# A change to a kernel

A Trainium2 kernel in raw Bass. Each change is traced through the code before it is run; then its result is given, and at the end why.

## The inputs

From the reference program:

~~~python
kernel_name = 'mk_sandwich_d1_jaxref_r4_2e9ffb'
_drawn_inputs = setup_inputs
def setup_inputs(seed: int=0):
    np.random.seed(seed)
    _w = jnp.asarray
    def _L0_attn_setup():
        import math
        import jax, jax.numpy as jnp
        import numpy as np
        N_HEADS = 16
        D_EMBED = 256
        key = jax.random.key(seed)
        ks = jax.random.split(key, 5)
        b, l, d = (2, 512, D_EMBED)
        return {'x': jax.random.normal(ks[0], (b, l, d), dtype=jnp.float32), 'w_in': jax.random.normal(ks[1], (3 * d, d), dtype=jnp.float32) * 0.02, 'b_in': jax.random.normal(ks[2], (3 * d,), dtype=jnp.float32) * 0.02, 'w_out': jax.random.normal(ks[3], (d, d), dtype=jnp.float32) * 0.02, 'b_out': jax.random.normal(ks[4], (d,), dtype=jnp.float32) * 0.02}
    _L0_attn_in = _L0_attn_setup()
    def _L0_ffn_setup():
        import jax, jax.numpy as jnp
        import numpy as np
        B, S, D, F, E, R = (4, 512, 256, 1024, 8, 4)
        key = jax.random.key(seed)
        ks = jax.random.split(key, 8)
        s_in = 1.0 / np.sqrt(D)
        s_ff = 1.0 / np.sqrt(F)
        return {'hidden_states': jax.random.normal(ks[0], (B, S, D), jnp.float32), 'gate_W': jax.random.normal(ks[1], (E, D), jnp.float32) * s_in, 'gate_b': jnp.zeros((E,), jnp.float32), 'wi_W': jax.random.normal(ks[2], (F, D), jnp.float32) * s_in, 'wi_b': jnp.zeros((F,), jnp.float32), 'wo_W': jax.random.normal(ks[3], (D, F), jnp.float32) * s_ff, 'wo_b': jnp.zeros((D,), jnp.float32), 'lora_A': jax.random.normal(ks[4], (E, R, D), jnp.float32) * s_in, 'lora_B': jax.random.normal(ks[5], (E, F, R), jnp.float32) * 0.02}
    _L0_ffn_in = _L0_ffn_setup()
    _d = {'L0_attn_x': _L0_attn_in['x'], 'L0_attn_w_in': _L0_attn_in['w_in'], 'L0_attn_b_in': _L0_attn_in['b_in'], 'L0_attn_w_out': _L0_attn_in['w_out'], 'L0_attn_b_out': _L0_attn_in['b_out'], 'L0_ffn_gate_W': _L0_ffn_in['gate_W'], 'L0_ffn_gate_b': _L0_ffn_in['gate_b'], 'L0_ffn_wi_W': _L0_ffn_in['wi_W'], 'L0_ffn_wi_b': _L0_ffn_in['wi_b'], 'L0_ffn_wo_W': _L0_ffn_in['wo_W'], 'L0_ffn_wo_b': _L0_ffn_in['wo_b'], 'L0_ffn_lora_A': _L0_ffn_in['lora_A'], 'L0_ffn_lora_B': _L0_ffn_in['lora_B']}
    _x0 = _d['L0_attn_x']
    _d['L0_attn_x'] = jax.random.normal(jax.random.fold_in(jax.random.key(seed), 1), (8, 512, 256), dtype=_x0.dtype)
    del _x0
    return _d
def setup_inputs(seed=0):
    import zlib
    import numpy as np
    out = dict(_drawn_inputs(seed))
    spreads = {'L0_ffn_gate_b': (0.0, 0.1), 'L0_ffn_wi_b': (0.0, 0.1), 'L0_ffn_wo_b': (0.0, 0.1)}
    factors = {}
    for name, (base, spread) in spreads.items():
        noise = np.random.default_rng([zlib.crc32(name.encode()), seed]).standard_normal(out[name].shape)
        drawn = base * np.exp(spread * noise) if base else spread * noise
        out[name] = jnp.asarray(drawn.astype(out[name].dtype))
    for name, factor in factors.items():
        out[name] = (out[name] * factor).astype(out[name].dtype)
    return out
~~~

## The kernel

This version passes the check below. Parts that the changes do not touch are left out, as marked.

~~~python
from contextlib import ExitStack
import numpy as np
import concourse.bass as bass
from concourse import mybir
F32 = mybir.dt.float32
F32R = mybir.dt.float32r
BF16 = mybir.dt.bfloat16
ALU = mybir.AluOpType
ACT = mybir.ActivationFunctionType
AX_X = mybir.AxisListType.X
B, L, D, H, F, E, R = 8, 512, 256, 16, 1024, 8, 4
NT = L // 128
EPS = 1e-5
PIECES = 5
XB = 4
PAIRS = 32
NS = 6
GATE_STEPS = 16
BV, BO, BW = slice(0, 256), slice(256, 512), slice(512, 768)
ALL, HALVES = (0, 1, 2, 3), ((0, 1), (2, 3))
def flat(ap):
    return ap.rearrange("p a b -> p (a b)")
def sandwich(nc, x, wqk, wv, bqk, wout, wgate, wi, lora, wib, wo, brows, bg, ident, out):
    with ExitStack() as ctx:
        def sb(name, shape, dt=F32):
            return ctx.enter_context(nc.sbuf_tensor(name, shape, dt))
        def sem(name):
            return ctx.enter_context(nc.semaphore(name))
        ps = [ctx.enter_context(nc.psum_tensor(f"ps{i}", [128, 512], F32)) for i in range(NS)]
        pu = [ctx.enter_context(nc.psum_tensor(f"pu{i}", [128, 512], F32)) for i in range(8 - NS)]
        xb = sb("xb", [128, XB, NT, D])
        xn = sb("xn", [128, NT, D])
        xnT = sb("xnT", [128, 2, 2, L], F32R)
        qk = sb("qk", [128, 4, 2, L], F32R)
        stack = sb("stack", [128, PIECES, 2, 2, L], F32R)
        vo = sb("vo", [128, 2, NT, D])
        oT = sb("oT", [128, 2, L])
        y = sb("y", [128, NT, D])
        y2 = sb("y2", [128, NT, D])
# ... lines 40 to 44 left out
        wi_r = sb("wi_r", [128, 2, 2, F], F32R)
        wo_r = sb("wo_r", [128, 2, 8, D], F32R)
        lb_r = sb("lb_r", [98, F], F32R)
        br_r = sb("br_r", [3, 768], BF16)
        wout_s = sb("wout_s", [128, 2, D])
        bqk_s = sb("bqk_s", [128, 4])
        wg_s = sb("wg_s", [128, 2, 40])
        bg_s = sb("bg_s", [40, 1])
        id_s = sb("id_s", [128, 128])
        ones_r = sb("ones_r", [3, 128], BF16)
        halves = sb("halves", [128, NT])
        w8 = sb("w8", [128, NT, E])
        nmax = sb("nmax", [128, 8])
# ... lines 58 to 70 left out
        wqk_st = flat(oT[:]).rearrange("p (c m) -> p c m", c=2)
        wv_st = y[:, 0:2, :]
        rows_st = flat(y2[0:1, 0:3, :])
        rest = y2[0:1, 3, :]
        rows23 = flat(vo[0:1, 0]).bitcast(BF16).rearrange("p (a b) -> p a b", a=2)
        wi_st = flat(vo[:, 1, :, :])
        wo_st = xb[:, 2:4].rearrange("p x t d -> p (x t d)").rearrange("p (f d) -> p f d", f=8)
        lst = flat(y2[0:98])
# ... lines 79 to 83 left out
        bg_loaded, wout_loaded, lora_loaded, rows_moved = sem("bg_l"), sem("wout_l"), sem("lora_l"), sem("rows_m")
        lora_moved = sem("lora_m")
        stacked = [sem(f"stacked{i}") for i in range(PIECES)]
        stored = [sem(f"stored{i}") for i in range(XB + 1)]
        const_set, rows_split = sem("const_set"), sem("rows_split")
        qk_split, v_split = sem("qk_split"), sem("v_split")
        late_high, late_low = sem("late_high"), sem("late_low")
        scored, maxed, exped = sem("scored"), sem("maxed"), sem("exped")
# ... lines 92 to 105 left out
        def tensor(e):
            turn = [0]
            def take(unit, signal, value):
                while turn[0] % len(banks) in filling:
                    turn[0] += 1
# ... lines 111 to 123 left out
            def pair(g):
                if g >= B * PAIRS:
                    return
                piece, t, c = g // 8, g % 8 // 2, g % 2
                if g % 8 == 0:
                    e.wait_ge(stacked[piece % PIECES], 128 * (piece // PIECES + 1))
                for p in range(2):
                    i = 2 * g + p
                    st = stack[64 * p:64 * p + 64, piece % PIECES]
                    if i >= NS:
                        e.wait_ge(exped, i - NS + 1)
                    e.matmul(ps[i % NS][:], st[:, 0, c, t * 128:(t + 1) * 128], st[:, 1, c, :], start=True,
                             stop=True).then_inc(scored, 1)
            def transposes(bank, src, c):
                for t in range(NT):
                    p = e.transpose(bank[:, t * 128:(t + 1) * 128], src[:, t, c * 128:(c + 1) * 128], id_s[:])
                return p
            def x_t(b, c):
                if here(b):
                    bank = banks[take(("xnT", b, c), xnT_low, 2 * b + c + 1)]
                    e.wait_ge(normed[0], 4 * b + 4)
                    transposes(bank, xn, c).then_inc(xnT_ps, 1)
            def q_k(b, m):
                if here(b):
                    bank = banks[take(("qk", b, m), qk_low, 4 * b + m + 1)]
                    if m == 0:
                        e.wait_ge(xnT_low, 2 * b + 2)
                    three(bank[:], lambda a, k: wqk_r[:, a, k, m * 128:(m + 1) * 128], lambda a, k: xnT[:, a, k, :],
                          (0, 1), True, True).then_inc(qk_ps, 1)
            def value(b, u):
                if here(b):
                    bank = banks[take(("v", b, u), v_here, 2 * b + u + 1)]
                    for k in range(2):
                        t = 2 * u + k
                        o = bank[:, k * 256:(k + 1) * 256]
                        three(o, lambda a, c: xnT[:, a, c, t * 128:(t + 1) * 128], lambda a, c: wv_r[:, a, c, :],
                              (0, 1), True, False)
                        p = e.matmul(o, ones_r[:], br_r[:, BV], start=False, stop=True)
                    p.then_inc(v_ps, 1)
            def o_t(b, c):
                if here(b):
                    bank = banks[take(("oT", b, c), oT_here, 2 * b + c + 1)]
                    e.wait_ge(scaled, 4 * b + 4)
                    transposes(bank, vo[:, b % 2], c).then_inc(oT_ps, 1)
            def project(b, u):
                if here(b):
                    bank = banks[take(("y", b, u), y_here, 2 * b + u + 1)]
                    e.wait_ge(oT_here, 2 * b + 2)
                    for k in range(2):
                        t = 2 * u + k
                        o = bank[:, k * 256:(k + 1) * 256]
                        for c in range(2):
                            e.matmul(o, oT[:, c, t * 128:(t + 1) * 128], wout_s[:, c, :], start=c == 0, stop=False)
                        p = e.matmul(o, ones_r[:], br_r[:, BO], start=False, stop=True)
                    p.then_inc(y_ps, 1)
            def y_t(b, c):
                if here(b):
                    bank = banks[take(("yT", b, c), yT_low, 2 * b + c + 1)]
                    e.wait_ge(normed[2], 4 * b + 4)
                    transposes(bank, y, c).then_inc(yT_ps, 1)
            def gate(b):
                if here(b):
                    bank = banks[take(("gate", b), gT_here, b + 1)]
                    e.wait_ge(yT_low, 2 * b + 2)
                    three(bank[0:40, :], lambda a, c: wg_r[:, a, c, :], lambda a, c: yT[:, a, c, :], (0, 1), True,
                          True).then_inc(gate_ps, 1)
            def gate_t(b):
                if here(b):
                    bank = banks[take(("gs", b), gated, GATE_STEPS * b + 1)]
                    e.wait_ge(gT_here, b + 1)
                    for t in range(NT):
                        p = e.transpose(bank[:, t * 40:(t + 1) * 40], gT[:, t * 128:(t + 1) * 128], id_s[0:40, 0:40])
                    p.then_inc(gs_ps, 1)
            def masked_t(b):
                if here(b):
                    bank = banks[take(("lt", b), lt_here, b + 1)]
                    e.wait_ge(gated, GATE_STEPS * b + GATE_STEPS)
                    for t in range(NT):
                        p = e.transpose(bank[0:98, t * 128:(t + 1) * 128], ms[:, t, :], id_s[:])
                    p.then_inc(lt_ps, 1)
            def f1(b, f):
                if here(b):
                    bank = banks[take(("f1", b, f), f1_low, 8 * b + f + 1)]
                    three(bank[:], lambda a, c: wi_r[:, a, c, f * 128:(f + 1) * 128], lambda a, c: yT[:, a, c, :],
                          (0, 1), True, False)
                    if f == 0:
                        e.wait_ge(lt_here, b + 1)
                    e.matmul(bank[:], lb_r[:, f * 128:(f + 1) * 128], lt_r[:], start=False, stop=True).then_inc(f1_ps, 1)
            def f2(b, t, part):
                if here(b):
                    u, k = divmod(t, 2)
# ... lines 215 to 228 left out
            e.wait_ge(qk_split, 5)
            q_k(0, 0), q_k(0, 1), q_k(0, 2), q_k(0, 3)
            e.wait_ge(v_split, 2)
            e.wait_ge(rows_moved, 32)
            e.wait_ge(const_set, 11)
            value(0, 0), value(0, 1)
            pair(0), pair(1)
            for b in range(B):
                def slot(s):
                    pair(PAIRS * b + s + 2)
                if b == 1:
                    e.wait_ge(wout_loaded, 16)
                    e.wait_ge(late_low, 11)
                    e.wait_ge(lora_moved, 16)
                slot(0), f1(b - 2, 5)
                slot(1), f1(b - 2, 6)
                slot(2), f1(b - 2, 7)
                slot(3), o_t(b - 1, 0)
                slot(4), o_t(b - 1, 1)
                slot(5), x_t(b + 1, 0)
                slot(6), project(b - 1, 0)
                slot(7), project(b - 1, 1)
                slot(8), x_t(b + 1, 1)
                slot(9), q_k(b + 1, 0)
                slot(10), q_k(b + 1, 1)
                slot(11), q_k(b + 1, 2)
                slot(12), q_k(b + 1, 3)
                slot(13), f2(b - 2, 0, 0)
                slot(14), f2(b - 2, 0, 1)
                slot(15), f2(b - 2, 1, 0)
                slot(16), f2(b - 2, 1, 1), y_t(b - 1, 0)
                slot(17)
                slot(18), y_t(b - 1, 1)
                slot(19), f2(b - 2, 2, 0)
                slot(20), gate(b - 1)
                slot(21), f2(b - 2, 2, 1)
                slot(22), gate_t(b - 1), f2(b - 2, 3, 0)
                slot(23), f2(b - 2, 3, 1)
                slot(24), value(b + 1, 0)
                slot(25), value(b + 1, 1)
                slot(26), masked_t(b - 1)
                slot(27), f1(b - 1, 0)
                slot(28), f1(b - 1, 1)
                slot(29), f1(b - 1, 2)
                slot(30), f1(b - 1, 3)
                slot(31), f1(b - 1, 4)
            b = B - 1
            f1(b - 1, 5), f1(b - 1, 6), f1(b - 1, 7)
            for bank in ps:
                held[len(banks)] = (exped, 2 * PAIRS * B)
                banks.append(bank)
# ... lines 280 to 289 left out
        def scalar(e):
            def pair(g):
                b, k = divmod(g, PAIRS)
                j, t, c = k // 8, k % 8 // 2, k % 2
                for p in range(2):
                    i = 2 * g + p
                    h = 8 * c + 2 * j + p
                    if b >= 2 and k == 0 and p == 0:
                        e.wait_ge(ratioed, 2 * (b - 2) + 2)
                    e.wait_ge(maxed, i + 1)
                    e.activation(ps[i % NS][:], ps[i % NS][:], ACT.Exp, bias=nmax[:, i % 8:i % 8 + 1],
                                 accum_out=ssum[:, b % 2, t, h:h + 1]).then_inc(exped, 1)
            def x_t(b, c):
                if here(b):
                    e.wait_ge(xnT_ps, 2 * b + c + 1)
                    e.activation(xnT[:, 0, c], bank_of["xnT", b, c][:], ACT.Copy).then_inc(xnT_high, 1)
            def q_k(b, m):
                if here(b):
                    if m == 0 and b:
                        for piece in range(4 * b - 4, 4 * b):
                            e.wait_ge(stacked[piece % PIECES], 128 * (piece // PIECES + 1))
                    e.wait_ge(qk_ps, 4 * b + m + 1)
                    e.activation(qk[:, m // 2 * 2, m % 2], bank_of["qk", b, m][:], ACT.Identity,
                                 bias=bqk_s[:, m:m + 1]).then_inc(qk_high, 1)
            def value(b, u):
                if here(b):
                    e.wait_ge(v_ps, 2 * b + u + 1)
                    e.activation(flat(vo[:, b % 2, 2 * u:2 * u + 2, :]), bank_of["v", b, u][:],
                                 ACT.Copy).then_inc(v_here, 1)
            def o_t(b, c):
                if here(b):
                    e.wait_ge(oT_ps, 2 * b + c + 1)
                    e.activation(oT[:, c, :], bank_of["oT", b, c][:], ACT.Copy).then_inc(oT_here, 1)
            def project(b, u):
                if here(b):
                    e.wait_ge(y_ps, 2 * b + u + 1)
                    e.activation(flat(y[:, 2 * u:2 * u + 2, :]), bank_of["y", b, u][:], ACT.Copy).then_inc(y_here, 1)
            def y_t(b, c):
                if here(b):
                    e.wait_ge(yT_ps, 2 * b + c + 1)
                    e.activation(yT[:, 0, c], bank_of["yT", b, c][:], ACT.Copy).then_inc(yT_high, 1)
            def gate(b):
                if here(b):
                    e.wait_ge(gate_ps, b + 1)
                    e.activation(gT, bank_of["gate", b][0:40, :], ACT.Identity, bias=bg_s[:, 0:1]).then_inc(gT_here, 1)
            def gate_exp(b):
                if here(b):
                    e.wait_ge(gated, GATE_STEPS * b + 3)
                    e.activation(g8[:, 1], g8[:, 0], ACT.Exp).then_inc(gate_exped, 1)
            def masked_t(b):
                if here(b):
                    e.wait_ge(lt_ps, b + 1)
                    e.activation(lt_r[:], bank_of["lt", b][0:98, :], ACT.Copy).then_inc(lt_here, 1)
            def f1(b, f):
                if here(b):
                    e.wait_ge(f1_ps, 8 * b + f + 1)
                    e.activation(inter[:, 0, f, :], bank_of["f1", b, f][:], ACT.Relu).then_inc(f1_high, 1)
            def f2(b, u):
                if here(b):
                    e.wait_ge(f2_ps, 2 * b + u + 1)
                    if b and u == 0:
                        e.wait_ge(added[3], 4 * b)
                    e.activation(flat(y2[:, 2 * u:2 * u + 2, :]), bank_of["f2", b, u][:], ACT.Copy).then_inc(y2_here, 1)
            def high(to, of, loaded, n):
                e.wait_ge(loaded, n)
                e.activation(to, of, ACT.Copy).then_inc(late_high, 1)
            def half(i):
                return slice(512 * i, 512 * i + 512)
# ... lines 358 to 360 left out
            e.wait_ge(bqk_loaded, 16)
            e.wait_ge(qk_split, 5)
            q_k(0, 0), q_k(0, 1), q_k(0, 2), q_k(0, 3)
            e.wait_ge(rows_moved, 32)
            value(0, 0), value(0, 1)
            for b in range(B):
                def slot(s):
                    pair(PAIRS * b + s)
                    if b == 0 and s == 0:
                        high(wg_r[:, 0], wg_s[:], wg_loaded, 16)
                    if b == 0 and 1 <= s < 5:
                        high(wo_r[:, 0, 2 * s - 2:2 * s], wo_st[:, 2 * s - 2:2 * s], wo_loaded, 16)
                    if b == 0 and 7 <= s < 9:
                        high(wi_r[:, 0, 1, half(s - 7)], wi_st[:, half(s - 7)], wi_loaded, 32)
                    if b == 0 and 15 <= s < 17:
                        high(lb_r[:, half(s - 15)], lst[:, half(s - 15)], lora_loaded, 32)
                if b == 1:
                    e.wait_ge(bg_loaded, 16)
                slot(0), f1(b - 2, 4)
                slot(1), f1(b - 2, 5)
                slot(2), f1(b - 2, 6)
                slot(3), f1(b - 2, 7)
                slot(4), o_t(b - 1, 0)
                slot(5), o_t(b - 1, 1)
                slot(6), x_t(b + 1, 0)
                slot(7), project(b - 1, 0)
                slot(8), project(b - 1, 1)
                slot(9), x_t(b + 1, 1)
                slot(10), q_k(b + 1, 0)
                slot(11), q_k(b + 1, 1)
                slot(12), q_k(b + 1, 2)
                slot(13), q_k(b + 1, 3)
                slot(14)
                slot(15)
                slot(16)
                slot(17), f2(b - 2, 0), y_t(b - 1, 0)
                slot(18)
                slot(19), y_t(b - 1, 1)
                slot(20)
                slot(21), gate(b - 1)
                slot(22)
                slot(23)
                slot(24), f2(b - 2, 1), gate_exp(b - 1)
                if b == 0:
                    e.wait_ge(late_low, 9)
                slot(25), value(b + 1, 0)
                slot(26), value(b + 1, 1)
                slot(27), masked_t(b - 1)
                slot(28), f1(b - 1, 0)
                slot(29), f1(b - 1, 1)
                slot(30), f1(b - 1, 2)
                slot(31), f1(b - 1, 3)
            b = B - 1
            for f in range(4, 8):
                f1(b - 1, f)
            o_t(b, 0), o_t(b, 1)
            project(b, 0), project(b, 1)
# ... lines 418 to 423 left out
        def vector(e):
            def pair(g):
                if g < B * PAIRS:
                    for i in (2 * g, 2 * g + 1):
                        e.wait_ge(scored, i + 1)
                        e.tensor_reduce(nmax[:, i % 8:i % 8 + 1], ps[i % NS][:], AX_X, ALU.max,
                                        negate=True).then_inc(maxed, 1)
            def low(to, bank, high, signal):
                e.tensor_tensor(to, bank[:], high.bitcast(F32), ALU.subtract).then_inc(signal, 1)
            def x_t(b, c):
                if here(b):
                    e.wait_ge(xnT_high, 2 * b + c + 1)
                    low(xnT[:, 1, c], bank_of["xnT", b, c], xnT[:, 0, c], xnT_low)
            def q_k(b, m):
                if here(b):
                    e.wait_ge(qk_high, 4 * b + m + 1)
                    e.scalar_tensor_tensor(qk[:, m // 2 * 2 + 1, m % 2], bank_of["qk", b, m][:], bqk_s[:, m:m + 1],
                                           qk[:, m // 2 * 2, m % 2].bitcast(F32), ALU.add,
                                           ALU.subtract).then_inc(qk_low, 1)
            def y_t(b, c):
                if here(b):
                    e.wait_ge(yT_high, 2 * b + c + 1)
                    low(yT[:, 1, c], bank_of["yT", b, c], yT[:, 0, c], yT_low)
            def f1(b, f):
                if here(b):
                    e.wait_ge(f1_high, 8 * b + f + 1)
                    e.scalar_tensor_tensor(inter[:, 1, f, :], bank_of["f1", b, f][:], 0.0,
                                           inter[:, 0, f, :].bitcast(F32), ALU.max, ALU.subtract).then_inc(f1_low, 1)
            def tile_stats(i, n, src, t):
                e.bn_stats(st6[n][:, t, :], src[:, t, :]).then_inc(stats[i], 1)
            def whole_stats(i, n, b, ts):
                e.wait_ge(stats[i], 8 * b + (4 if ts[0] else 0) + len(ts))
                for t in ts:
                    e.bn_aggr(mv[n][:, t, :], st6[n][:, t, :]).then_inc(stats[i], 1)
            def x_stats(b):
                if here(b):
                    e.wait_ge(x_loaded[b % XB], 16 * (b // XB + 1))
                    if b:
                        e.wait_ge(normed[0], 4 * b)
                    for t in ALL:
                        tile_stats(0, 0, xb[:, b % XB], t)
                    whole_stats(0, 0, b, ALL)
            def y_stats(b, ts=ALL):
                if here(b):
                    for t in ts:
                        if t % 2 == 0:
                            e.wait_ge(y_here, 2 * b + t // 2 + 1)
                        tile_stats(1, 1, y, t)
                    whole_stats(1, 1, b, ts)
            def sum_stats(b, ts=ALL):
                if here(b):
                    for t in ts:
                        e.wait_ge(added[1], 4 * b + t + 1)
                        tile_stats(2, 1, xb[:, b % XB], t)
                    whole_stats(2, 1, b, ts)
            def y2_stats(b, ts=ALL):
                if here(b):
                    for t in ts:
                        if t % 2 == 0:
                            e.wait_ge(y2_here, 2 * b + t // 2 + 1)
                        tile_stats(3, 2, y2, t)
                    whole_stats(3, 2, b, ts)
            def ratio(b):
                if here(b):
                    e.wait_ge(exped, 2 * PAIRS * (b + 1))
                    if b:
                        e.wait_ge(scaled, 4 * b)
                    e.reciprocal(srec[:], ssum[:, b % 2]).then_inc(ratioed, 1)
                    e.wait_ge(ratioed, 2 * b + 1)
                    e.tensor_tensor(sone[:], ssum[:, b % 2], srec[:], ALU.mult).then_inc(ratioed, 1)
            def wide(i):
                return g1[:, i, :].unsqueeze(2).to_broadcast([128, NT, E])
            def gate_1(b):
                if here(b):
                    n = GATE_STEPS * b
                    lg = gs[:, :, 0:8]
                    e.wait_ge(gs_ps, b + 1)
                    e.tensor_copy(flat(gs[:]), bank_of["gs", b][:, 0:160]).then_inc(gated, 1)
                    e.wait_ge(gated, n + 1)
                    e.tensor_reduce(g1[:, 0, :], lg, AX_X, ALU.max).then_inc(gated, 1)
                    e.wait_ge(gated, n + 2)
                    e.tensor_tensor(g8[:, 0], lg, wide(0), ALU.subtract).then_inc(gated, 1)
            def gate_2(b):
                if here(b):
                    n = GATE_STEPS * b
                    e.wait_ge(gate_exped, b + 1)
                    e.tensor_reduce(g1[:, 1, :], g8[:, 1], AX_X, ALU.add).then_inc(gated, 1)
                    e.wait_ge(gated, n + 4)
                    e.reciprocal(g1[:, 2, :], g1[:, 1, :]).then_inc(gated, 1)
                    e.wait_ge(gated, n + 5)
                    e.tensor_tensor(g8[:, 2], g8[:, 1], wide(2), ALU.mult).then_inc(gated, 1)
                    e.wait_ge(gated, n + 6)
                    e.tensor_reduce(g1[:, 3, :], g8[:, 2], AX_X, ALU.max).then_inc(gated, 1)
            def gate_3(b):
                if here(b):
                    n = GATE_STEPS * b
                    e.wait_ge(gated, n + 7)
                    e.tensor_tensor(g8[:, 3], g8[:, 2], wide(3), ALU.is_equal).then_inc(gated, 1)
                    e.wait_ge(gated, n + 8)
                    e.tensor_tensor(g8[:, 4], g8[:, 3], w8[:], ALU.mult).then_inc(gated, 1)
                    e.wait_ge(gated, n + 9)
                    e.tensor_reduce(g1[:, 4, :], g8[:, 4], AX_X, ALU.max).then_inc(gated, 1)
                    e.wait_ge(gated, n + 10)
                    e.tensor_tensor(g8[:, 5], g8[:, 4], wide(4), ALU.is_equal).then_inc(gated, 1)
            def gate_4(b):
                if here(b):
                    n = GATE_STEPS * b
                    mlf = ml[:].rearrange("p t e r -> p t (e r)")
                    e.wait_ge(gated, n + 11)
                    e.tensor_tensor(ml[:], gs[:, :, 8:40].rearrange("p t (e r) -> p t e r", e=E),
                                    g8[:, 5].unsqueeze(3).to_broadcast([128, NT, E, R]), ALU.mult).then_inc(gated, 1)
                    e.wait_ge(gated, n + 12)
                    e.tensor_copy(mh[:], mlf).then_inc(gated, 1)
                    if b:
                        e.wait_ge(lt_ps, b)
                    e.wait_ge(gated, n + 13)
                    for k in range(2):
                        e.tensor_copy(ms[:, :, 32 * k:32 * k + 32], mh[:].bitcast(F32)).then_inc(gated, 1)
                    e.tensor_tensor(ms[:, :, 64:96], mlf, mh[:].bitcast(F32), ALU.subtract).then_inc(gated, 1)
            def norm(i, n, dst, src, b, ts):
                e.wait_ge(rstd[i], 3 * b + 3 if ts[0] == 0 else 3 * b + 6)
                for t in ts:
# ... lines 546 to 551 left out
            def late(to, whole, high, n):
                e.wait_ge(late_high, n)
                e.tensor_tensor(to, whole, high.bitcast(F32), ALU.subtract).then_inc(late_low, 1)
            def half(i):
                return slice(512 * i, 512 * i + 512)
            x_stats(0)
            e.wait_ge(wqk_loaded, 16)
            for i, (lo, hi, k) in enumerate(((0, 256, 0.25), (256, 512, 1.0))):
                e.tensor_scalar(wqk_r[:, 0, :, lo:hi], wqk_st[:, :, lo:hi], k, None, ALU.mult).then_inc(qk_split, 1)
                e.wait_ge(qk_split, 2 * i + 1)
                e.scalar_tensor_tensor(wqk_r[:, 1, :, lo:hi], wqk_st[:, :, lo:hi], k,
                                       wqk_r[:, 0, :, lo:hi].bitcast(F32), ALU.mult, ALU.subtract).then_inc(qk_split, 1)
            e.wait_ge(bqk_loaded, 16)
            e.tensor_scalar(bqk_s[:, 0:2], bqk_s[:, 0:2], 0.25, None, ALU.mult).then_inc(qk_split, 1)
# ... lines 566 to 569 left out
            e.wait_ge(v_split, 1)
            e.tensor_tensor(wv_r[:, 1], wv_st, wv_r[:, 0].bitcast(F32), ALU.subtract).then_inc(v_split, 1)
            q_k(0, 0), q_k(0, 1), q_k(0, 2), q_k(0, 3)
            for i in range(2):
                late(wi_r[:, 1, 0, half(i)], wi_st[:, half(i)], wi_r[:, 0, 0, half(i)], i + 1)
            pair(0)
            for b in range(B):
                def slot(s):
# ... lines 578 to 586 left out
                    if b == 0 and s == 17:
                        e.wait_ge(late_high, 11)
                        e.tensor_tensor(rl, lst[96:97], lb_r[96:97].bitcast(F32), ALU.subtract).then_inc(late_low, 1)
                    if b == 0 and s == 18:
                        e.tensor_tensor(lb_r[32:64], lst[32:64], lb_r[32:64].bitcast(F32),
                                        ALU.subtract).then_inc(late_low, 1)
                f1(b - 2, 3), slot(0), ratio(b - 1)
                f1(b - 2, 4), slot(1), x_stats(b + 1)
                f1(b - 2, 5), slot(2)
                f1(b - 2, 6), slot(3)
                f1(b - 2, 7), slot(4)
                slot(5)
                slot(6)
                x_t(b + 1, 0), slot(7)
                slot(8), y_stats(b - 1)
                slot(9)
                x_t(b + 1, 1), slot(10)
                q_k(b + 1, 0), slot(11)
                q_k(b + 1, 1), slot(12)
                q_k(b + 1, 2), slot(13), sum_stats(b - 1)
                q_k(b + 1, 3), slot(14)
                slot(15)
                slot(16)
                slot(17)
                y_t(b - 1, 0), slot(18)
                slot(19)
                y_t(b - 1, 1), slot(20)
                slot(21)
                slot(22)
                slot(23), gate_1(b - 1)
                slot(24)
                gate_2(b - 1), slot(25), gate_3(b - 1)
                gate_4(b - 1), slot(26), y2_stats(b - 2)
                slot(27)
                slot(28)
                f1(b - 1, 0), slot(29)
                f1(b - 1, 1), slot(30)
                f1(b - 1, 2), slot(31)
            b = B - 1
            f1(b - 1, 3)
            ratio(b)
            for f in range(4, 8):
                f1(b - 1, f)
            y_stats(b, HALVES[0]), y_stats(b, HALVES[1])
            for ts in HALVES:
# ... lines 632 to 643 left out
        def pool(e):
            def spread(i, n, b, ts=ALL):
# ... lines 646 to 652 left out
                return k + 3
            def norm(i, n, dst, src, b):
                e.wait_ge(rstd[i], spread(i, n, b))
                for t in ALL:
# ... lines 657 to 662 left out
            def x_norm(b):
                if here(b):
                    if b:
                        e.wait_ge(xnT_ps, 2 * b)
                    norm(0, 0, xn, xb[:, b % XB], b)
# ... lines 668 to 681 left out
            def y2_norm(b):
                if here(b):
                    norm(3, 2, y2, y2, b), add(3, y2, b)
            e.memset(ones_r[:], 1.0).then_inc(const_set, 1)
            e.memset(halves[:], -0.5).then_inc(const_set, 1)
            for i in range(E):
                e.memset(w8[:, :, i:i + 1], float(E - i)).then_inc(const_set, 1)
            e.memset(ms[:, :, 96:98], 1.0).then_inc(const_set, 1)
            e.wait_ge(const_set, 11)
            x_norm(0)
            e.wait_ge(rows_loaded, 16)
            for i in range(3):
                n = slice(256 * i, 256 * i + 256)
                e.tensor_copy(br_r[0:1, n], rows_st[:, n]).then_inc(rows_split, 1)
                e.wait_ge(rows_split, 4 * i + 1)
                e.tensor_tensor(rest, rows_st[:, n], br_r[0:1, n], ALU.subtract).then_inc(rows_split, 1)
                e.wait_ge(rows_split, 4 * i + 2)
                e.tensor_copy(rows23[:, 0, n], rest).then_inc(rows_split, 1)
                e.wait_ge(rows_split, 4 * i + 3)
                e.tensor_tensor(rows23[:, 1, n], rest, rows23[:, 0, n], ALU.subtract).then_inc(rows_split, 1)
                e.wait_ge(rows_split, 4 * i + 4)
            for b in range(B):
                scale(b - 1)
                x_norm(b + 1)
# ... lines 706 to 716 left out
        def sync(e):
            def load_x(b):
                if here(b):
                    if b >= XB:
                        e.wait_ge(stored[b % XB], 16 * (b // XB))
                    e.dma_start(xb[:, b % XB], x[b].rearrange("(t p) d -> p t d", p=128)).then_inc(x_loaded[b % XB], 16)
            def stacks(b, j):
                if here(b):
                    piece = 4 * b + j
                    ring = piece % PIECES
                    e.wait_ge(qk_low, 4 * b + 4)
                    if piece >= PIECES:
                        e.wait_ge(scored, 16 * (piece - PIECES) + 16)
                    for p in range(2):
                        for t in range(4):
                            qa, ka, s = t // 2, 2 + t % 2, 2 * j + p
                            dst = stack[64 * p + t:64 * p + 64:4, ring].rearrange("p q c l -> p q (c l)")
                            src = qk[s:128:8, qa:ka + 1:ka - qa].rearrange("p q c l -> p q (c l)")
                            e.dma_start(dst.bitcast(F32), src.bitcast(F32)).then_inc(stacked[ring], 16)
            def store(b):
                if here(b):
                    e.wait_ge(added[3], 4 * b + 4)
                    e.dma_start(out[b].rearrange("(t p) d -> p t d", p=128), xb[:, b % XB]).then_inc(stored[b % XB], 16)
# ... lines 740 to 743 left out
            e.dma_start(wv_st, wv).then_inc(wv_loaded, 16)
            e.dma_start(rows_st, brows).then_inc(rows_loaded, 16)
            load_x(1)
            e.dma_start(wo_st, wo).then_inc(wo_loaded, 16)
            e.dma_start(wi_st, wi[:, 0, :]).then_inc(wi_loaded, 16)
            e.dma_start(wg_s[:], wgate).then_inc(wg_loaded, 16)
            e.dma_start(bg_s[:], bg).then_inc(bg_loaded, 16)
            e.dma_start(wout_s[:], wout).then_inc(wout_loaded, 16)
            e.wait_ge(rows_split, 12)
            for i in range(2):
                e.dma_start(br_r[i + 1:i + 2, :], rows23[:, i, 0:768]).then_inc(rows_moved, 16)
            stacks(0, 0)
            e.wait_ge(late_low, 2)
            e.dma_start(wi_st, wi[:, 1, :]).then_inc(wi_loaded, 16)
            e.dma_start(lst[0:96], lora).then_inc(lora_loaded, 16)
            e.dma_start(lst[96:98], wib).then_inc(lora_loaded, 16)
            stacks(0, 1), stacks(0, 2), stacks(0, 3)
            e.wait_ge(late_low, 7)
            load_x(2), load_x(3)
            e.wait_ge(late_low, 11)
            e.dma_start(lb_r[97:98].bitcast(F32), rl.bitcast(F32)).then_inc(lora_moved, 16)
            for b in range(B):
                stacks(b + 1, 0), stacks(b + 1, 1), stacks(b + 1, 2), stacks(b + 1, 3)
                store(b - 2), load_x(b + 2 if b >= 2 else B)
            store(B - 2)
            b = B - 1
            for i, (t, n) in enumerate(((2, slice(0, 2)), (4, slice(2, 4)))):
                e.wait_ge(added[3], 4 * b + t)
# ... lines 772 to 778 left out
        def _(e):
            tensor(e)
# ... lines 781 to 792 left out
def kernel(L0_attn_x, L0_attn_w_in, L0_attn_b_in, L0_attn_w_out, L0_attn_b_out, L0_ffn_gate_W, L0_ffn_gate_b,
# ... lines 794 to 823 left out
    for name, a in ins.items():
        a = np.ascontiguousarray(a)
        arrays["in_" + name] = a
        aps.append(nc.dram_tensor("in_" + name, a.shape, mybir.dt.from_np(a.dtype), kind="ExternalInput").ap())
    aps.append(nc.dram_tensor("out_y", (B, L, D), F32, kind="ExternalOutput").ap())
# ... lines 829 to 832 left out
~~~

## The check

Each version is built for the chip and then run in the instruction-level simulator with its race detector on. The run must end, and the outputs must be finite and agree with the reference within bounds. A version can fail by a data race, a semaphore race, a deadlock, NaN or inf, wrong values, a read of memory that it has not written, or a refusal by the build. The simulator fills memory that was never written with NaN and refuses most reads of bytes that still belong to an earlier tile. The race detector takes semaphore waits and drains, with what follows from them, as order. Queue order serves between TensorE's matmuls and transposes, except in the row-tile case below; on another engine it does not order a compute instruction's write after an earlier compute instruction's read, whatever the distance. It also counts as data races, when nothing orders them, two engines on one PSUM bank and 32-partition quadrant, reads included; two matmuls from different row tiles of one tiling mode into one bank and quadrant; and two Pool instructions in which different Q7 cores both read or both write the same 16 partitions, the cores being counted from each operand's start partition. A wait on an engine's compute instruction covers its earlier compute instructions. Most reads of SBUF or PSUM bytes last written under another tensor's name are refused, padding included.

## Change 1, to the kernel above

~~~diff
--- before.py
+++ after.py
@@ -4,18 +4,18 @@
 from concourse import mybir
 F32 = mybir.dt.float32
 F32R = mybir.dt.float32r
-BF16 = mybir.dt.bfloat16
 ALU = mybir.AluOpType
 ACT = mybir.ActivationFunctionType
 AX_X = mybir.AxisListType.X
 B, L, D, H, F, E, R = 8, 512, 256, 16, 1024, 8, 4
 NT = L // 128
 EPS = 1e-5
-PIECES = 5
+PIECES = 3
 XB = 4
 PAIRS = 32
 NS = 6
 GATE_STEPS = 16
+CONSTS = 12
 BV, BO, BW = slice(0, 256), slice(256, 512), slice(512, 768)
 ALL, HALVES = (0, 1, 2, 3), ((0, 1), (2, 3))
 def flat(ap):
@@ -32,7 +32,7 @@
         xn = sb("xn", [128, NT, D])
         xnT = sb("xnT", [128, 2, 2, L], F32R)
         qk = sb("qk", [128, 4, 2, L], F32R)
-        stack = sb("stack", [128, PIECES, 2, 2, L], F32R)
+        stack = sb("stack", [128, PIECES, 3, 2, L], F32R)
         vo = sb("vo", [128, 2, NT, D])
         oT = sb("oT", [128, 2, L])
         y = sb("y", [128, NT, D])
@@ -45,13 +45,13 @@
         wi_r = sb("wi_r", [128, 2, 2, F], F32R)
         wo_r = sb("wo_r", [128, 2, 8, D], F32R)
         lb_r = sb("lb_r", [98, F], F32R)
-        br_r = sb("br_r", [3, 768], BF16)
+        br_r = sb("br_r", [128, 768], F32R)
         wout_s = sb("wout_s", [128, 2, D])
         bqk_s = sb("bqk_s", [128, 4])
         wg_s = sb("wg_s", [128, 2, 40])
         bg_s = sb("bg_s", [40, 1])
         id_s = sb("id_s", [128, 128])
-        ones_r = sb("ones_r", [3, 128], BF16)
+        ones_r = sb("ones_r", [128, 128], F32R)
         halves = sb("halves", [128, NT])
         w8 = sb("w8", [128, NT, E])
         nmax = sb("nmax", [128, 8])
@@ -71,8 +71,7 @@
         wqk_st = flat(oT[:]).rearrange("p (c m) -> p c m", c=2)
         wv_st = y[:, 0:2, :]
         rows_st = flat(y2[0:1, 0:3, :])
-        rest = y2[0:1, 3, :]
-        rows23 = flat(vo[0:1, 0]).bitcast(BF16).rearrange("p (a b) -> p a b", a=2)
+        rows_low = flat(vo[0:1, 0])[:, 0:768].bitcast(F32R)
         wi_st = flat(vo[:, 1, :, :])
         wo_st = xb[:, 2:4].rearrange("p x t d -> p (x t d)").rearrange("p (f d) -> p f d", f=8)
         lst = flat(y2[0:98])
@@ -85,7 +84,7 @@
         lora_moved = sem("lora_m")
         stacked = [sem(f"stacked{i}") for i in range(PIECES)]
         stored = [sem(f"stored{i}") for i in range(XB + 1)]
-        const_set, rows_split = sem("const_set"), sem("rows_split")
+        const_set, rows_split, zeroed = sem("const_set"), sem("rows_split"), sem("zeroed")
         qk_split, v_split = sem("qk_split"), sem("v_split")
         late_high, late_low = sem("late_high"), sem("late_low")
         scored, maxed, exped = sem("scored"), sem("maxed"), sem("exped")
@@ -129,10 +128,10 @@
                     e.wait_ge(stacked[piece % PIECES], 128 * (piece // PIECES + 1))
                 for p in range(2):
                     i = 2 * g + p
-                    st = stack[64 * p:64 * p + 64, piece % PIECES]
                     if i >= NS:
                         e.wait_ge(exped, i - NS + 1)
-                    e.matmul(ps[i % NS][:], st[:, 0, c, t * 128:(t + 1) * 128], st[:, 1, c, :], start=True,
+                    st = stack[:, piece % PIECES]
+                    e.matmul(ps[i % NS][:], st[:, 1 - p, c, t * 128:(t + 1) * 128], st[:, 2, c, :], start=True,
                              stop=True).then_inc(scored, 1)
             def transposes(bank, src, c):
                 for t in range(NT):
@@ -229,9 +228,10 @@
             e.wait_ge(qk_split, 5)
             q_k(0, 0), q_k(0, 1), q_k(0, 2), q_k(0, 3)
             e.wait_ge(v_split, 2)
-            e.wait_ge(rows_moved, 32)
-            e.wait_ge(const_set, 11)
+            e.wait_ge(rows_moved, 16)
+            e.wait_ge(const_set, CONSTS)
             value(0, 0), value(0, 1)
+            e.wait_ge(zeroed, 2 * PIECES)
             pair(0), pair(1)
             for b in range(B):
                 def slot(s):
@@ -240,40 +240,41 @@
                     e.wait_ge(wout_loaded, 16)
                     e.wait_ge(late_low, 11)
                     e.wait_ge(lora_moved, 16)
-                slot(0), f1(b - 2, 5)
-                slot(1), f1(b - 2, 6)
-                slot(2), f1(b - 2, 7)
-                slot(3), o_t(b - 1, 0)
-                slot(4), o_t(b - 1, 1)
-                slot(5), x_t(b + 1, 0)
-                slot(6), project(b - 1, 0)
-                slot(7), project(b - 1, 1)
-                slot(8), x_t(b + 1, 1)
-                slot(9), q_k(b + 1, 0)
-                slot(10), q_k(b + 1, 1)
-                slot(11), q_k(b + 1, 2)
-                slot(12), q_k(b + 1, 3)
-                slot(13), f2(b - 2, 0, 0)
-                slot(14), f2(b - 2, 0, 1)
-                slot(15), f2(b - 2, 1, 0)
-                slot(16), f2(b - 2, 1, 1), y_t(b - 1, 0)
-                slot(17)
-                slot(18), y_t(b - 1, 1)
-                slot(19), f2(b - 2, 2, 0)
-                slot(20), gate(b - 1)
-                slot(21), f2(b - 2, 2, 1)
-                slot(22), gate_t(b - 1), f2(b - 2, 3, 0)
-                slot(23), f2(b - 2, 3, 1)
-                slot(24), value(b + 1, 0)
-                slot(25), value(b + 1, 1)
-                slot(26), masked_t(b - 1)
-                slot(27), f1(b - 1, 0)
-                slot(28), f1(b - 1, 1)
-                slot(29), f1(b - 1, 2)
-                slot(30), f1(b - 1, 3)
-                slot(31), f1(b - 1, 4)
+                slot(0), f1(b - 2, 3)
+                slot(1), f1(b - 2, 4)
+                slot(2), f1(b - 2, 5)
+                slot(3), o_t(b - 1, 0), o_t(b - 1, 1)
+                slot(4), f1(b - 2, 6)
+                slot(5), project(b - 1, 0)
+                slot(6), project(b - 1, 1)
+                slot(7), f1(b - 2, 7)
+                slot(8), x_t(b + 1, 0)
+                slot(9)
+                slot(10), x_t(b + 1, 1)
+                slot(11), f2(b - 2, 0, 0)
+                slot(12), f2(b - 2, 0, 1)
+                slot(13), q_k(b + 1, 0)
+                slot(14), q_k(b + 1, 1)
+                slot(15), q_k(b + 1, 2)
+                slot(16), q_k(b + 1, 3)
+                slot(17), f2(b - 2, 1, 0), y_t(b - 1, 0)
+                slot(18), f2(b - 2, 1, 1)
+                slot(19), y_t(b - 1, 1)
+                slot(20), f2(b - 2, 2, 0)
+                slot(21), gate(b - 1)
+                slot(22), f2(b - 2, 2, 1)
+                slot(23), gate_t(b - 1), f2(b - 2, 3, 0)
+                slot(24), f2(b - 2, 3, 1)
+                slot(25), value(b + 1, 0)
+                slot(26), value(b + 1, 1)
+                slot(27)
+                slot(28), masked_t(b - 1)
+                slot(29), f1(b - 1, 0)
+                slot(30), f1(b - 1, 1)
+                slot(31), f1(b - 1, 2)
             b = B - 1
-            f1(b - 1, 5), f1(b - 1, 6), f1(b - 1, 7)
+            for f in range(3, 8):
+                f1(b - 1, f)
             for bank in ps:
                 held[len(banks)] = (exped, 2 * PAIRS * B)
                 banks.append(bank)
@@ -361,7 +362,7 @@
             e.wait_ge(bqk_loaded, 16)
             e.wait_ge(qk_split, 5)
             q_k(0, 0), q_k(0, 1), q_k(0, 2), q_k(0, 3)
-            e.wait_ge(rows_moved, 32)
+            e.wait_ge(rows_moved, 16)
             value(0, 0), value(0, 1)
             for b in range(B):
                 def slot(s):
@@ -376,42 +377,42 @@
                         high(lb_r[:, half(s - 15)], lst[:, half(s - 15)], lora_loaded, 32)
                 if b == 1:
                     e.wait_ge(bg_loaded, 16)
-                slot(0), f1(b - 2, 4)
-                slot(1), f1(b - 2, 5)
-                slot(2), f1(b - 2, 6)
-                slot(3), f1(b - 2, 7)
-                slot(4), o_t(b - 1, 0)
-                slot(5), o_t(b - 1, 1)
-                slot(6), x_t(b + 1, 0)
-                slot(7), project(b - 1, 0)
-                slot(8), project(b - 1, 1)
-                slot(9), x_t(b + 1, 1)
-                slot(10), q_k(b + 1, 0)
-                slot(11), q_k(b + 1, 1)
-                slot(12), q_k(b + 1, 2)
-                slot(13), q_k(b + 1, 3)
-                slot(14)
-                slot(15)
-                slot(16)
-                slot(17), f2(b - 2, 0), y_t(b - 1, 0)
-                slot(18)
-                slot(19), y_t(b - 1, 1)
-                slot(20)
-                slot(21), gate(b - 1)
-                slot(22)
+                slot(0), f1(b - 2, 2)
+                slot(1), f1(b - 2, 3)
+                slot(2), f1(b - 2, 4)
+                slot(3), f1(b - 2, 5)
+                slot(4), o_t(b - 1, 0), o_t(b - 1, 1)
+                slot(5), f1(b - 2, 6)
+                slot(6), project(b - 1, 0)
+                slot(7), project(b - 1, 1)
+                slot(8), f1(b - 2, 7)
+                slot(9), x_t(b + 1, 0)
+                slot(10)
+                slot(11), x_t(b + 1, 1)
+                slot(12)
+                slot(13)
+                slot(14), q_k(b + 1, 0)
+                slot(15), q_k(b + 1, 1)
+                slot(16), q_k(b + 1, 2)
+                slot(17), q_k(b + 1, 3)
+                slot(18), y_t(b - 1, 0)
+                slot(19), f2(b - 2, 0)
+                slot(20), y_t(b - 1, 1)
+                slot(21)
+                slot(22), gate(b - 1)
                 slot(23)
-                slot(24), f2(b - 2, 1), gate_exp(b - 1)
+                slot(24)
+                slot(25), f2(b - 2, 1), gate_exp(b - 1)
                 if b == 0:
                     e.wait_ge(late_low, 9)
-                slot(25), value(b + 1, 0)
-                slot(26), value(b + 1, 1)
-                slot(27), masked_t(b - 1)
-                slot(28), f1(b - 1, 0)
-                slot(29), f1(b - 1, 1)
-                slot(30), f1(b - 1, 2)
-                slot(31), f1(b - 1, 3)
+                slot(26), value(b + 1, 0)
+                slot(27), value(b + 1, 1)
+                slot(28)
+                slot(29), masked_t(b - 1)
+                slot(30), f1(b - 1, 0)
+                slot(31), f1(b - 1, 1)
             b = B - 1
-            for f in range(4, 8):
+            for f in range(2, 8):
                 f1(b - 1, f)
             o_t(b, 0), o_t(b, 1)
             project(b, 0), project(b, 1)
@@ -554,6 +555,9 @@
                 e.tensor_tensor(to, whole, high.bitcast(F32), ALU.subtract).then_inc(late_low, 1)
             def half(i):
                 return slice(512 * i, 512 * i + 512)
+            for i in range(PIECES):
+                e.memset(flat(stack[0:64, i, 0]).bitcast(F32), 0.0).then_inc(zeroed, 1)
+                e.memset(flat(stack[64:128, i, 1]).bitcast(F32), 0.0).then_inc(zeroed, 1)
             x_stats(0)
             e.wait_ge(wqk_loaded, 16)
             for i, (lo, hi, k) in enumerate(((0, 256, 0.25), (256, 512, 1.0))):
@@ -590,42 +594,42 @@
                     if b == 0 and s == 18:
                         e.tensor_tensor(lb_r[32:64], lst[32:64], lb_r[32:64].bitcast(F32),
                                         ALU.subtract).then_inc(late_low, 1)
-                f1(b - 2, 3), slot(0), ratio(b - 1)
-                f1(b - 2, 4), slot(1), x_stats(b + 1)
-                f1(b - 2, 5), slot(2)
-                f1(b - 2, 6), slot(3)
-                f1(b - 2, 7), slot(4)
+                f1(b - 2, 1), slot(0), ratio(b - 1)
+                f1(b - 2, 2), slot(1)
+                f1(b - 2, 3), slot(2)
+                f1(b - 2, 4), slot(3)
+                f1(b - 2, 5), slot(4), x_stats(b + 1)
                 slot(5)
-                slot(6)
-                x_t(b + 1, 0), slot(7)
+                f1(b - 2, 6), slot(6)
+                slot(7)
                 slot(8), y_stats(b - 1)
-                slot(9)
-                x_t(b + 1, 1), slot(10)
-                q_k(b + 1, 0), slot(11)
-                q_k(b + 1, 1), slot(12)
-                q_k(b + 1, 2), slot(13), sum_stats(b - 1)
-                q_k(b + 1, 3), slot(14)
-                slot(15)
-                slot(16)
-                slot(17)
-                y_t(b - 1, 0), slot(18)
-                slot(19)
-                y_t(b - 1, 1), slot(20)
-                slot(21)
+                f1(b - 2, 7), slot(9)
+                x_t(b + 1, 0), slot(10)
+                slot(11)
+                x_t(b + 1, 1), slot(12)
+                slot(13)
+                sum_stats(b - 1), slot(14)
+                q_k(b + 1, 0), slot(15)
+                q_k(b + 1, 1), slot(16)
+                q_k(b + 1, 2), slot(17)
+                q_k(b + 1, 3), slot(18)
+                y_t(b - 1, 0), slot(19)
+                slot(20)
+                y_t(b - 1, 1), slot(21)
                 slot(22)
-                slot(23), gate_1(b - 1)
-                slot(24)
-                gate_2(b - 1), slot(25), gate_3(b - 1)
-                gate_4(b - 1), slot(26), y2_stats(b - 2)
-                slot(27)
+                slot(23)
+                slot(24), gate_1(b - 1)
+                slot(25)
+                gate_2(b - 1), slot(26), gate_3(b - 1)
+                gate_4(b - 1), slot(27), y2_stats(b - 2)
                 slot(28)
-                f1(b - 1, 0), slot(29)
-                f1(b - 1, 1), slot(30)
-                f1(b - 1, 2), slot(31)
+                slot(29)
+                slot(30)
+                f1(b - 1, 0), slot(31)
             b = B - 1
-            f1(b - 1, 3)
+            f1(b - 1, 1)
             ratio(b)
-            for f in range(4, 8):
+            for f in range(2, 8):
                 f1(b - 1, f)
             y_stats(b, HALVES[0]), y_stats(b, HALVES[1])
             for ts in HALVES:
@@ -682,24 +686,21 @@
             def y2_norm(b):
                 if here(b):
                     norm(3, 2, y2, y2, b), add(3, y2, b)
-            e.memset(ones_r[:], 1.0).then_inc(const_set, 1)
+            e.memset(ones_r[:].bitcast(F32), 1.0).then_inc(const_set, 1)
+            e.memset(br_r[:].bitcast(F32), 0.0).then_inc(const_set, 1)
             e.memset(halves[:], -0.5).then_inc(const_set, 1)
             for i in range(E):
                 e.memset(w8[:, :, i:i + 1], float(E - i)).then_inc(const_set, 1)
             e.memset(ms[:, :, 96:98], 1.0).then_inc(const_set, 1)
-            e.wait_ge(const_set, 11)
+            e.wait_ge(const_set, CONSTS)
             x_norm(0)
             e.wait_ge(rows_loaded, 16)
             for i in range(3):
                 n = slice(256 * i, 256 * i + 256)
                 e.tensor_copy(br_r[0:1, n], rows_st[:, n]).then_inc(rows_split, 1)
-                e.wait_ge(rows_split, 4 * i + 1)
-                e.tensor_tensor(rest, rows_st[:, n], br_r[0:1, n], ALU.subtract).then_inc(rows_split, 1)
-                e.wait_ge(rows_split, 4 * i + 2)
-                e.tensor_copy(rows23[:, 0, n], rest).then_inc(rows_split, 1)
-                e.wait_ge(rows_split, 4 * i + 3)
-                e.tensor_tensor(rows23[:, 1, n], rest, rows23[:, 0, n], ALU.subtract).then_inc(rows_split, 1)
-                e.wait_ge(rows_split, 4 * i + 4)
+                e.wait_ge(rows_split, 2 * i + 1)
+                e.tensor_tensor(rows_low[:, n], rows_st[:, n], br_r[0:1, n].bitcast(F32),
+                                ALU.subtract).then_inc(rows_split, 1)
             for b in range(B):
                 scale(b - 1)
                 x_norm(b + 1)
@@ -730,7 +731,8 @@
                     for p in range(2):
                         for t in range(4):
                             qa, ka, s = t // 2, 2 + t % 2, 2 * j + p
-                            dst = stack[64 * p + t:64 * p + 64:4, ring].rearrange("p q c l -> p q (c l)")
+                            dst = stack[64 * p + t:64 * p + 64:4, ring, 1 - p:3:1 + p].rearrange(
+                                "p q c l -> p q (c l)")
                             src = qk[s:128:8, qa:ka + 1:ka - qa].rearrange("p q c l -> p q (c l)")
                             e.dma_start(dst.bitcast(F32), src.bitcast(F32)).then_inc(stacked[ring], 16)
             def store(b):
@@ -749,22 +751,25 @@
             e.dma_start(wg_s[:], wgate).then_inc(wg_loaded, 16)
             e.dma_start(bg_s[:], bg).then_inc(bg_loaded, 16)
             e.dma_start(wout_s[:], wout).then_inc(wout_loaded, 16)
-            e.wait_ge(rows_split, 12)
-            for i in range(2):
-                e.dma_start(br_r[i + 1:i + 2, :], rows23[:, i, 0:768]).then_inc(rows_moved, 16)
+            e.wait_ge(rows_split, 6)
+            e.dma_start(br_r[1:2].bitcast(F32), rows_low.bitcast(F32)).then_inc(rows_moved, 16)
             stacks(0, 0)
             e.wait_ge(late_low, 2)
             e.dma_start(wi_st, wi[:, 1, :]).then_inc(wi_loaded, 16)
             e.dma_start(lst[0:96], lora).then_inc(lora_loaded, 16)
             e.dma_start(lst[96:98], wib).then_inc(lora_loaded, 16)
-            stacks(0, 1), stacks(0, 2), stacks(0, 3)
+            stacks(0, 1), stacks(0, 2)
             e.wait_ge(late_low, 7)
             load_x(2), load_x(3)
+            stacks(0, 3)
             e.wait_ge(late_low, 11)
             e.dma_start(lb_r[97:98].bitcast(F32), rl.bitcast(F32)).then_inc(lora_moved, 16)
             for b in range(B):
-                stacks(b + 1, 0), stacks(b + 1, 1), stacks(b + 1, 2), stacks(b + 1, 3)
+                if b:
+                    stacks(b, 3)
+                stacks(b + 1, 0), stacks(b + 1, 1)
                 store(b - 2), load_x(b + 2 if b >= 2 else B)
+                stacks(b + 1, 2)
             store(B - 2)
             b = B - 1
             for i, (t, n) in enumerate(((2, slice(0, 2)), (4, slice(2, 4)))):
~~~

### Trace

1. Diff in order.
- Header: `BF16` goes, `PIECES` 5 to 3, `CONSTS = 12`.
- `stack` becomes [128, 3, 3, 2, 512]; `br_r` and `ones_r` become 128-partition F32R; `rest`/`rows23` give way to `rows_low`; `zeroed` is added.
- tensor: `pair` uses all 128 rows with `st[:, 1 - p]` against `st[:, 2]`; waits become `rows_moved` 16, `CONSTS`, `zeroed` 6; the slot table moves.
- scalar: `rows_moved` 16; table moves; epilogue f from 2.
- vector: six memsets; table moves; epilogue f from 1.
- pool: F32 memsets, one on `br_r`; two-part row split.
- sync: new `dst` slabs, one row move, `stacks(b, 3)` later, `stacks(b + 1, 2)` behind `store`.

2. Space. `stack` falls from 40960 to 36864 bytes per partition. `br_r` grows 1536 to 3072, `ones_r` 256 to 512. The net is 2304 bytes less.

3. Is every `stack` byte that a matmul reads written? For p=0, `1 - p:3:1 + p` is 1:3:1, slabs 1 and 2, rows 0:64. For p=1 it is 0:3:2, slabs 0 and 2, rows 64:128. The memsets fill slab 0 rows 0:64 and slab 1 rows 64:128. Matmul p=0 reads slab 1: q above, zeros below, times slab 2, full of K. Matmul p=1 reads slab 0: zeros, then q. Products equal the old 64-row ones. Memset and DMA regions are disjoint, and `e.wait_ge(zeroed, 2 * PIECES)` is 6, matching 3 x 2 increments. Zeros are never overwritten.

4. Bias rows. `const_set`: ones, `br_r`, halves, 8 of w8, ms = 12. Pool waits 12 before `tensor_copy(br_r[0:1, n])`. Increments of `rows_split` are 1,2 / 3,4 / 5,6; the waits 1, 3, 5 each stand after exactly that many increments, so the copy is covered. All operands start at partition 0, so one Q7 core serves them. Sync waits 6, then moves `rows_low` to row 1; this also follows the memset. Rows 2 to 127 are zero and ones are 1.0, so high + low is added. The matmul pairs F32R with F32R.

5. Overlays. `rows_low` uses 768 of 1024 floats of `vo[0:1, 0]`. Scalar writes that `vo` half after `rows_moved` 16, one DMA. `rows_st` in `y2` is overwritten by the lora DMA only after sync's `rows_split` 6. Closed.

6. Ring of 3: overwrite hazard. Piece 3 waits `scored` 16, the 16 matmuls of piece 0. Piece 4 waits 32, piece 31 waits 16*28+16 = 464. Each piece adds 8 x 16 = 128 to `stacked[ring]`; the thresholds for piece 3 are 256 on ring 0. The next piece's increments are issued after `scored`, hence after PE passed the previous threshold, so a threshold is reached only by its own piece. Scalar's waits before overwriting `qk` cover pieces 4b-4 to 4b-1; two share a ring, but its value is monotone and the later wait is the higher.

7. Could sync deadlock? b=0: pieces 0,1,2 need no `scored`; `stacks(0, 3)` needs `late_low` 7 and g up to 7. Scalar's wo copies finish at s=4 and need no piece 3. The vector slots producing the count are left out in part, but PE needs piece 3 only at g=24, slot 22. Scalar `q_k(1, 0)` at slot 14 needs piece 3, issued by then. `late_low` 11 comes from vector slots 17 and 18, which need g near 19. Then piece 4 is needed at g=32, PE slot 30.
Middle b: `stacks(b, 3)` needs `scored` 64b+16; `stacks(b + 1, 1)` needs 64b+48, reached by PE slot 21. `store(b - 2)` follows vector's `y2_stats(b - 2)` after slot 27; piece (b+1, 2) is first needed at PE slot 14 of b+1. `load_x(b + 2)` waits on that store only, and feeds `x_stats` after slot 4 of the iteration b+1. Last: b=6 issues (7,0), (7,1), (7,2), b=7 issues (7,3). All 32 pieces appear once.

8. Slot tables. PE slot s needs `exped` of pair s-1, so a scalar unit at S needs PE at s ≤ S+1, and a vector unit placed before slot V needs S ≤ V. PE/scalar/vector positions: f1_3 0/1/2, f1_5 2/3/4, oT 3/4, f1_6 4/5/6, project 5,6/6,7, f1_7 7/8/9, xT 8,10/9,11/10,12, qk 13-16/14-17/15-18, yT 17,19/18,20/19,21, gate 21/22, gs 23/vector 24, value 25,26/26,27, lt 28/29, f1_0 29/30/31, f1_1 30/31/next 0, f1_2 31/next 0/next 1. All hold. f2 ends at PE 18 and 24, scalar 19 and 25.

9. Two general banks with one filling. f2 starts at PE slot 11, so does q_k starve? `take` is partly left out, but with one bank only, qk1 at slot 14 needs qk0's `qk_low`, vector before slot 15. That needs pair 15; PE has issued pair 16. qk2 needs before-16 with pair 17 issued, qk3 before-17, and yT0 at 17 needs qk3 before slot 18, with pair 19 issued. Gate at 21 needs yT1 before vector slot 21. gs at 23 needs `gT_here` at scalar 22. value at 25 needs gate_1 after vector slot 24, or f2's scalar 25: both reachable. f1_2 at 31 needs f1_0 before 31. No cycle.

10. Do moved units clobber buffers? `yT` is rewritten after `yT_ps`, issued by PE after f1(b-2, 7) at slot 7. `lt_r` is rewritten after `lt_ps`, likewise later. `inter` is rewritten after f1(b-1, 0) at slot 29, past f2's end at 24. `oT` and `y` are rewritten behind `oT_ps`/`y_ps`, later on PE than the previous batch's readers. The TensorE page of the Trainium skill has matmuls completing in program order. `x_stats(b + 1)` keeps its `normed[0]` wait.

11. Epilogue. f1(6, 3..7) on PE, 2..7 on scalar, 1 then 2..7 on vector: loop counts end at f=2, 1 and 0, so all eight occur once. `ratio(7)` waits 512 exps, which scalar reaches in its loop.

12. Legality. Memsets start at partitions 0 and 64, write SBUF through F32 views, and PE reads the same tensor name. Full-height matmuls remove the row tiles and bring no new PSUM sharing.

13. Weighing: no fault follows from the printed lines. The riskiest access is the read of the unstacked half of the q slabs, closed by `e.wait_ge(zeroed, 2 * PIECES)`; next is the three-piece ring, closed by the `scored` wait. Residual doubt lies in omitted lines and the tight bank order. The forecast is a pass.

Verdict before the run: it passes the check (chance of passing: 85 in 100).

### Result

The version passed the check. It also gave the right result on a Trainium2 chip.

## Why change 1 passed

A near version deadlocked:

~~~text
DeadlockException: Deadlock detected!
simulate(): machine quiescent with 56 timeline(s) still parked — deadlock:
  core 0 I-224: parked on SemWait { wait: SyncWait { sync_type: semaphore, id: 153, ant_name: Some("qk_low"), wait_mode: sem_ge_imm, wait_value: Some(5), wait_reg: None }, receive_overhead_ns: 29 }
~~~

From that version to this one:

~~~diff
--- before.py
+++ after.py
@@ -762,8 +762,11 @@
             e.wait_ge(late_low, 7)
             load_x(2), load_x(3)
+            stacks(0, 3)
             e.wait_ge(late_low, 11)
             e.dma_start(lb_r[97:98].bitcast(F32), rl.bitcast(F32)).then_inc(lora_moved, 16)
             for b in range(B):
-                stacks(b, 3), stacks(b + 1, 0), stacks(b + 1, 1)
+                if b:
+                    stacks(b, 3)
+                stacks(b + 1, 0), stacks(b + 1, 1)
                 store(b - 2), load_x(b + 2 if b >= 2 else B)
                 stacks(b + 1, 2)
~~~

The riskiest place is piece 3 in the first batch. Scalar's `q_k(1, 0)`, after slot 14, waits for all of batch 0's pieces, among them `stacked[0]` at 256, before it overwrites `qk`. Vector's `q_k(1, 0)`, before slot 15, then needs `qk_high` 5. The last two counts of `late_low` come from Vector's later branches `s == 17` and `s == 18`.

The passing version issues `stacks(0, 3)` after `e.wait_ge(late_low, 7)` and before `e.wait_ge(late_low, 11)`. Its `scored` 16 needs only piece 0's matmuls.

The near version issued it behind the wait for 11. That closes a cycle: sync waits for Vector, Vector for Scalar's `qk_high`, Scalar for piece 3, which sync has yet to send. The message shows I-224 parked on `qk_low` 5. That is the release value of the bank held by `("qk", 1, 0)`, so I-224 is likely a TensorE wait made by `take`; sync's own wait there would be for 8. The message does not print the other members; they follow from the code. The rule is the code's in-order waits: an increment needed by a wait must not stand behind it in a cycle. The printed result reports a correct run on the chip too.

The trace in hindsight. Step 7 decided it: it puts `stacks(0, 3)` behind `late_low` 7, has Scalar's `q_k(1, 0)` at slot 14 need piece 3, and takes `late_low` 11 from Vector slots 17 and 18. The last two are links of the near version's cycle. Recounted: 128 per piece, `scored` 64b+16 and 64b+48, and PE slots 22 and 30 all stand. Steps 7 and 8 rest partly on the left-out lines of Vector's `slot`, and step 9 on those of `take`. The pass settles their doubt about a hang for this build.

To carry over. When a ring gets shorter and its DMAs move among waits on one queue, trace for the first batch which later engine work produces each awaited count, and whether that work needs a DMA still queued behind the wait.
